# RWKV time mixing with a shared and routed top-two expert layer

A Trainium2 kernel in raw Bass, and a series of changes to it. Each change is traced through the code, then its result is given.

The kernel runs in two phases over five engine queues that only semaphores order against each other. The first phase walks `NCH` chunks of 512 tokens: it normalises them, computes the RWKV recurrence with scans, adds the residual, routes each token to two experts, and scatters normalised rows to `d_xd` and shared-expert rows to `d_xs`. The second phase walks `NB` = 2 * `NB1` blocks of 256 rows, `NB1` per expert choice: `sp` loads a block into one of 12 `xb` slots and the earlier sum into one of 12 `yb` slots, and the engines apply that block's expert and add. Blocks of the first half are scattered to `d_ys`; those of the second half are scaled, added to the rebuilt residual in `xk`, and scattered to `out`. Slots are reused once `landed` shows that the scatter which last read them has finished.

## The inputs

The reference program's inputs, by name, type and shape:

~~~text
L0_attn_x: float32 [8, 2048, 256]
L0_attn_time_decay: float32 [256]
L0_attn_time_first: float32 [256]
L0_attn_time_mix_k: float32 [1, 1, 256]
L0_attn_time_mix_v: float32 [1, 1, 256]
L0_attn_time_mix_r: float32 [1, 1, 256]
L0_attn_Wk: float32 [256, 256]
L0_attn_Wv: float32 [256, 256]
L0_attn_Wr: float32 [256, 256]
L0_attn_Wo: float32 [256, 256]
L0_ffn_router_w: float32 [256, 8]
L0_ffn_w1: float32 [8, 256, 256]
L0_ffn_w2: float32 [8, 256, 256]
L0_ffn_shared_gate_up: float32 [256, 512]
L0_ffn_shared_down: float32 [256, 256]
L0_ffn_shared_gate_w: float32 [256, 1]
~~~

## The kernel

This version passes the check below. Parts that the changes do not touch are left out, as marked.

~~~python
from contextlib import ExitStack
import concourse.bass as bass
from concourse import mybir
ALU = mybir.AluOpType
ACT = mybir.ActivationFunctionType
AX_X = mybir.AxisListType.X
F32 = mybir.dt.float32
F32R = mybir.dt.float32r
BF16 = mybir.dt.bfloat16
U32 = mybir.dt.uint32
I32 = mybir.dt.int32
P = 128
TC = 512
NT = TC // P
EPS = 1e-5
EBOUND = 2.0 ** 57
CARRY = 4
BLK = 256
XW = 272
def rwkv_moe(nc, x, decay, u_in, mix_k, mix_v, mix_r, wkT, wvT, wrT, woT, router, w1, w2,
             gate_up, down, gate_w, out):
    B, T, D = x.shape
    E = w1.shape[0]
    H = D // P
    N = B * T
    NCH = N // TC
    assert D == 256 and E == 8 and T == CARRY * TC
    RW = E + 2
    CAP = N + BLK
    C_W, C_POS, C_TOK, C_EXT = D, D + 2, D + 3, D + 4
    NEXT = XW - C_EXT
    SKIP = 2.0
    NF = N // BLK
    NB1 = NF + E - 1
    NB = 2 * NB1
    NBP = NB1 + 1
    NX = NYB = 12
    LY = 2
    LT = 6
    NPR = 4
    NPAIR = (NB1 + 1) // 2
    NJ = N // BLK
    x_v = x.rearrange("b (c j p) d -> (b c) p j d", j=NT, p=P)
    out_r = out.rearrange("b t d -> (b t) d")
    d_xd = [nc.dram_tensor(f"d_xd{s}", [E * CAP + BLK, XW], F32).ap() for s in range(2)]
    d_xs = nc.dram_tensor("d_xs", [E * CAP + BLK, D], F32).ap()
    d_ys = nc.dram_tensor("d_ys", [E * CAP + BLK, D], F32).ap()
    with ExitStack() as ctx:
        def sb(name, shape, dt=F32):
            return ctx.enter_context(nc.sbuf_tensor(name, shape, dt))
        def sem(name):
            return ctx.enter_context(nc.semaphore(name))
        weh = sb("weh", [P, E * 1024], F32R)
        wel = sb("wel", [P, E * 1024], F32R)
        wqh = sb("wqh", [P, 3, 2, H, D], F32R)
        wql = sb("wql", [P, 3, 2, H, D], F32R)
        woh = sb("woh", [P, H, D], F32R)
# ... lines 58 to 141 left out
        PS = [ctx.enter_context(nc.psum_tensor(f"PS{i}", [P, TC], F32)) for i in range(8)]
# ... lines 143 to 152 left out
        def src_mat(m):
            return m.rearrange("(a p) n -> p a n", p=P)
        def flat(t):
            return t[:, :, :].rearrange("p a t -> p (a t)")
        stage = [kk, vv, tr, dl]
        loads = [[src_mat(wkT), src_mat(wvT)], [src_mat(wrT), src_mat(woT)], [src_mat(gate_up)], [src_mat(down)]]
        NP = 6
        EORDER = list(range(E))
# ... lines 161 to 245 left out
        s_yo = [sem(f"s_yo{i}") for i in range(NYB)]
        s_yl = [sem(f"s_yl{i}") for i in range(NYB)]
        s_Tx = sem("s_Tx")
        s_xh = sem("s_xh")
        s_xl = sem("s_xl")
        s_hid = sem("s_hid")
        s_sil = sem("s_sil")
        s_w1h = sem("s_w1h")
        s_w1l = sem("s_w1l")
        s_ah = sem("s_ah")
        s_al2 = sem("s_al2")
        s_yp = sem("s_yp")
        s_y = sem("s_y")
        s_cen = sem("s_cen")
        s_sqw = sem("s_sqw")
        s_vaw = sem("s_vaw")
        s_rsw = sem("s_rsw")
        s_back = sem("s_back")
        s_backa = sem("s_backa")
        s_fin = sem("s_fin")
        R_LG, R_TOP, R_EX, R_IDX, R_IDF, R_MM = range(1, 7)
        NRO = 6
        L_POS, L_TB, L_PM, L_POSA, L_IX, L_P2, L_DST = range(1, 8)
        NPL = 7
        W_SUM, W_SG, W_CW = range(2, 5)
        NWT = 4
        NCONST = 16
        NCN = 4
        def n(c, per, k):
            return c * per + k
        def rows(t):
            return flat(t).rearrange("p (j d) -> p j d", j=NT)
        old = [t[:, :, :, :, :].rearrange("p q s a n -> p (q s a n)").bitcast(F32) for t in (wqh, wql)]
        old += [flat(t).bitcast(F32) for t in (wgh, wgl)]
        xb = [old[i // 5][:, i % 5 * 2 * XW:(i % 5 + 1) * 2 * XW] for i in range(10)] + [t[:, 0:2 * XW] for t in old[2:4]]
        xb = [t.rearrange("p (j d) -> p j d", j=2) for t in xb]
        sil = [flat(t)[:, i * 2 * D:(i + 1) * 2 * D] for t, i in ((al, 0), (be, 0), (al, 1))]
# ... lines 283 to 300 left out
        def h2n_of(m):
            return h2x if m == NCH - 1 else h2n[:, :, :]
        def ysh_of(m):
            return xin[:, :, :] if m == NCH - 1 else ysh[:, :, :]
        def landed(w):
            return s_yo[w % NYB], 32 * (w // NYB + 1)
        def on(c):
            return 0 <= c < NCH
        block = ctx.enter_context(nc.Block())
        @block.sync
        def _(sp):
            def load_weights(m):
                for i, src in enumerate(loads[m]):
                    w = src.shape[2]
                    dst = flat(stage[m])[:, i * H * w:(i + 1) * H * w]
                    sp.dma_start(dst.rearrange("p (a n) -> p a n", a=H), src).then_inc(s_wld[m], 16)
# ... lines 317 to 329 left out
            def tails():
# ... lines 331 to 340 left out
                for e in range(E):
                    r = sp.value_load(tail[0:1, 0, e:e + 1], min_val=0, max_val=E * CAP - BLK)
                    sp.dma_start(d_xd[0][bass.ds(r, BLK), :].rearrange("(p j) d -> p j d", p=P), zt).then_inc(s_tail, 16)
                    ends.append(r)
                return ends
            def shared_tails(ends):
                for r in ends:
                    sp.dma_start(d_xs[bass.ds(r, BLK), :].rearrange("(p j) d -> p j d", p=P), zt[:, :, 0:D]).then_inc(s_tail3, 16)
            def tail_2(e):
                r = sp.value_load(tail[0:1, 1, e:e + 1], min_val=0, max_val=E * CAP - BLK)
                sp.dma_start(d_xd[1][bass.ds(r, BLK), :].rearrange("(p j) d -> p j d", p=P), zt).then_inc(s_tail2, 16)
                sp.dma_start(d_ys[bass.ds(r, BLK), :].rearrange("(p j) d -> p j d", p=P), zt[:, :, 0:D]).then_inc(s_tail4, 16)
            sp.wait_ge(s_wl, NP)
            sp.dma_start(x1[:, :, :], x_v[0]).then_inc(s_xr, 16)
            for i in range(NCH + 4):
                if i % 2 == 0 and i // 2 < E:
                    raw = wel[:, i // 2 * 1024:(i // 2 + 1) * 1024].bitcast(F32)
                    if i:
                        sp.wait_ge(s_we, 32 * (i // 2))
                    for k, src in enumerate((w1[i // 2], w2[i // 2])):
                        sp.dma_start(raw[:, k * H * D:(k + 1) * H * D].rearrange("p (a n) -> p a n", a=H), src_mat(src)
                                     ).then_inc(s_we, 16)
                if 0 < i < NCH:
                    sp.wait_ge(s_nx, n(i - 1, NT, NT))
                    sp.dma_start(xin[:, :, :], x_v[i]).then_inc(s_x, 16)
                if 0 < i - 3 < NCH:
                    sp.wait_ge(s_h2, n(i - 3 - 1, NT, NT))
                    sp.dma_start(x1[:, :, :], x_v[i - 3]).then_inc(s_xr, 16)
            ends = tails()
            sp.wait_ge(s_tab, 3)
            sp.wait_ge(s_sct, 16 * 2 * NT * NCH)
            sp.wait_ge(s_tail, 16 * (E + 2))
            first_row = {}
            LATE = 20
            def load_block(b):
                if b >= NX:
                    sp.wait_ge(*landed(b - NX))
                s = b // NB1
                r = sp.value_load(tabx[0:1, s, b % NB1:b % NB1 + 1], min_val=0, max_val=E * CAP)
                first_row[b % (LT + 1)] = r
                sp.dma_start(xb[b % NX], d_xd[s][bass.ds(r, BLK), :].rearrange("(p j) d -> p j d", p=P)
                             ).then_inc(s_xb[b % NX], 16)
            def load_result(w):
                if w >= NYB:
                    sp.wait_ge(*landed(w - NYB))
                rows_in = d_xs if w < NB1 else d_ys
                sp.dma_start(yb[w % NYB], rows_in[bass.ds(first_row[w % (LT + 1)], BLK), :].rearrange("(p j) d -> p j d", p=P)
                             ).then_inc(s_yl[w % NYB], 16)
            for b in range(NB + LY):
                if b == NB1:
                    sp.wait_ge(s_tab, 5)
                    sp.wait_ge(s_tail2, 16 * E)
                if b < NB:
                    load_block(b)
                if b == LT - 2:
                    shared_tails(ends)
                if b >= LATE and (b - LATE) % 4 == 0 and (b - LATE) // 4 < E:
                    tail_2((b - LATE) // 4)
                due = [b - LY] if LY <= b < NB + LY and (b - LY) % NB1 >= LT - LY else []
                if b % NB1 == LT and b < NB:
                    due = list(range(b - LT, b - LY + 1))
                for w in due:
                    if w == 0:
                        sp.wait_ge(s_scy, 16 * NT * NCH)
                        sp.wait_ge(s_tail3, 16 * (E + 1))
                    if w == NB1:
                        sp.wait_ge(s_tail4, 16 * (E + 1))
                        for k in range(NB1 - NYB, NB1):
                            sp.wait_ge(*landed(k))
                    load_result(w)
            for w in range(NB - NYB, NB):
                sp.wait_ge(*landed(w))
        @block.gpsimd
        def _(pool):
            g = nc.gpsimd
            g.memset(ident[:, :], 0.0).then_inc(s_const, 1)
            g.memset(lowf[:, :], 1.0).then_inc(s_const, 1)
            pool.wait_ge(s_const, 2)
            g.affine_select(out=ident[:, :], in_=ident[:, :], compare_op=ALU.not_equal, fill=1.0,
                            base=0, pattern=[[-1, P]], channel_multiplier=1).then_inc(s_const, 1)
            g.affine_select(out=lowf[:, :], in_=lowf[:, :], compare_op=ALU.is_gt, fill=0.0,
                            base=0, pattern=[[1, P]], channel_multiplier=-1).then_inc(s_const, 1)
            g.memset(rwf[:, :, :], 0.0).then_inc(s_const, 1)
            g.memset(mhalf[:, :], -0.5).then_inc(s_const, 1)
            g.memset(zero[:, :], 0.0).then_inc(s_const, 1)
            g.memset(mh4[:, :], -0.5).then_inc(s_const, 1)
            g.memset(ext[:, :, :, :], 0.0).then_inc(s_const, 1)
            g.memset(oneb[:, :], 1.0).then_inc(s_const, 1)
            g.memset(ones8[:, :], 1.0).then_inc(s_const, 1)
# ... lines 430 to 441 left out
            def norm_scale(w, c, mvw, nm):
                pool.wait_ge(s_mv[w], n(c, NT, NT))
                g.tensor_scalar(var[:, w, :], mvw[:, :, 1], EPS, None, ALU.add).then_inc(s_va[w], 1)
                g.tensor_scalar(nm, mvw[:, :, 0], -1.0, None, ALU.mult).then_inc(s_va[w], 1)
                pool.wait_ge(s_va[w], n(c, 2, 2))
                g.tensor_tensor(rstd[:, w, :], var[:, w, :], mhalf[:, :], ALU.pow).then_inc(s_rs[w], 1)
                pool.wait_ge(s_rs[w], c + 1)
                g.tensor_tensor(nb[:, w, :], nm, rstd[:, w, :], ALU.mult).then_inc(s_nb[w], 1)
            def scale_in(c):
                if c:
                    pool.wait_ge(s_nx, n(c - 1, NT, NT))
                if c >= 4:
                    pool.wait_ge(s_sqh, n(c - 4, NT, NT))
                    pool.wait_ge(s_nb[2], c - 3)
                    pool.wait_ge(s_ex, n(c - 4, 2, 2))
                norm_scale(0, c, mv[:, 0, :, :], nmx[:, c % 4, :])
            def scale_o(m):
                pool.wait_ge(s_sqo, n(m, NT, NT))
                if m:
                    pool.wait_ge(s_x1, n(m - 1, NT, NT))
                g.tensor_scalar(var[:, 1, :], sq[:, 0, :], 1.0 / D, EPS, ALU.mult, ALU.add).then_inc(s_va[1], 1)
                pool.wait_ge(s_va[1], m + 1)
                g.tensor_tensor(rstd[:, 1, :], var[:, 1, :], mhalf[:, :], ALU.pow).then_inc(s_rs[1], 1)
            def scale_h2(m):
                pool.wait_ge(s_sqh, n(m, NT, NT))
                if m:
                    pool.wait_ge(s_h2, n(m - 1, NT, NT))
                g.tensor_scalar(var[:, 2, :], sq[:, 1, :], 1.0 / D, EPS, ALU.mult, ALU.add).then_inc(s_va[2], 1)
                pool.wait_ge(s_va[2], m + 1)
                g.tensor_tensor(rstd[:, 2, :], var[:, 2, :], mhalf[:, :], ALU.pow).then_inc(s_rs[2], 1)
                pool.wait_ge(s_rs[2], m + 1)
                g.tensor_tensor(nb[:, 2, :], nmx[:, m % 4, :], rstd[:, 2, :], ALU.mult).then_inc(s_nb[2], 1)
                if m >= 2:
                    pool.wait_ge(s_exc, m - 1)
                g.tensor_tensor(ext[:, m % 2, :, 0], var[:, 2, :], rstd[:, 2, :], ALU.mult).then_inc(s_ex, 1)
                g.tensor_scalar(ext[:, m % 2, :, 1], nmx[:, m % 4, :], -1.0, None, ALU.mult).then_inc(s_ex, 1)
            def scatter(m, s):
                if s == 0:
                    pool.wait_ge(s_h2, n(m, NT, NT))
                    pool.wait_ge(s_ex, n(m, 2, 2))
                    g.tensor_copy(h2n_of(m)[:, :, C_EXT:XW], ext[:, m % 2, :, :]).then_inc(s_exc, 1)
                    pool.wait_ge(s_exc, m + 1)
                pool.wait_ge(s_pl, n(m, NPL, L_DST))
                pool.wait_ge(s_wt, n(m, NWT, W_CW))
                for j in range(NT):
                    k = s * NT + j
                    g.indirect_dma_start(d_xd[s], bass.IndirectOffsetOnAxis(ap=ixs[:, m % 2, k:k + 1], axis=0),
                                         h2n_of(m)[:, j, :], None).then_inc(s_sct, 16)
            def shared_scatter(m):
                pool.wait_ge(s_pl, n(m, NPL, L_IX))
                for j in range(NT):
                    pool.wait_ge(s_ys, n(m, NT, j + 1))
                    g.indirect_dma_start(d_xs, bass.IndirectOffsetOnAxis(ap=ixs[:, m % 2, j:j + 1], axis=0),
                                         ysh_of(m)[:, j, :], None).then_inc(s_scy, 16)
            scale_in(0)
            for i in range(NCH + 6):
# ... lines 498 to 516 left out
            def rows_at(w, j, col):
                return bass.IndirectOffsetOnAxis(ap=xb[w % NX][:, j, col:col + 1].bitcast(U32), axis=0)
            def sums_out(w):
                pool.wait_ge(s_y, 2 * (w + 1))
                for j in range(2):
                    g.indirect_dma_start(d_ys, rows_at(w, j, C_POS), yb[w % NYB][:, j, :], None,
                                         bounds_check=E * CAP - 1, oob_is_err=False).then_inc(s_yo[w % NYB], 16)
            def last_scale(q):
                many = min(2, NB1 - 2 * q)
                at = slice(0, 2 * many)
                pool.wait_ge(s_sqw, 2 * (2 * q + many))
                if q >= NPR:
                    pool.wait_ge(s_fin, 4 * (q - NPR + 1))
                g.tensor_scalar(varw[:, q % NPR, at], sqw[:, q % NPR, at], 1.0 / D, EPS, ALU.mult, ALU.add).then_inc(s_vaw, 1)
                pool.wait_ge(s_vaw, q + 1)
                g.tensor_tensor(rsw[:, q % NPR, at], varw[:, q % NPR, at], mh4[:, at], ALU.pow).then_inc(s_rsw, 1)
            def tokens_out(v):
                w = NB1 + v
                pool.wait_ge(s_fin, 2 * (v + 1))
                for j in range(2):
                    g.indirect_dma_start(out_r, rows_at(w, j, C_TOK), yb[w % NYB][:, j, :], None,
                                         bounds_check=N - 1, oob_is_err=False).then_inc(s_yo[w % NYB], 16)
            for w in range(NB1):
                sums_out(w)
# ... lines 541 to 547 left out
        def _(act):
            A = nc.scalar
            copy = A.copy
            def all_of(t):
                return t[:, :, :].rearrange("p a n -> p (a n)")
            A.preload_act_table_set("natural_log_exp_and_others")
            def high_mix(i, t):
                act.wait_ge(s_tmp, 4 * (i + 1))
                copy(wqh[:, i, :, :, :].rearrange("p s a n -> p (s a n)"), flat(t)[:, 0:4 * D]).then_inc(s_wh, 1)
            def experts_high(es):
                act.wait_ge(s_cen, NCN * (E + 1))
                for e in es:
                    cols = slice(e * 1024, (e + 1) * 1024)
                    copy(weh[:, cols], wel[:, cols].bitcast(F32)).then_inc(s_wh, 1)
            def k_out(i):
                if i:
                    act.wait_ge(s_scn, n(i - 1, 2, 2))
                for a in range(H):
                    act.wait_ge(s_pk, n(i, 2, a + 1))
                    copy(kk[:, a, :], pK[a][:, :]).then_inc(s_k, 1)
            def v_out(i):
                if i:
                    act.wait_ge(s_bv, i)
                    act.wait_ge(s_ev, i)
                for a in range(H):
                    act.wait_ge(s_pv, n(i, 2, a + 1))
                    copy(vv[:, a, :], pV[a][:, :]).then_inc(s_v, 1)
            def x_normed(c):
# ... lines 576 to 579 left out
                for j in range(NT):
                    A.activation(nx[:, j, :], xin[:, j, :], ACT.Identity, bias=nb[:, 0, j:j + 1],
                                 scale=rstd[:, 0, j:j + 1]).then_inc(s_nx, 1)
            def shared_out(m):
                act.wait_ge(s_wt, n(m, NWT, W_SG))
                if 0 < m < NCH - 1:
                    act.wait_ge(s_scy, 16 * NT * m)
                for j in range(NT):
                    act.wait_ge(s_dn, n(m, 2, j // 2 + 1))
                    A.activation(ysh_of(m)[:, j, :], pN[j // 2][:, (j % 2) * D:(j % 2 + 1) * D], ACT.Copy,
                                 scale=ssum[:, m % 2, 1, j:j + 1]).then_inc(s_ys, 1)
            def beta(i):
                act.wait_ge(s_dl, i + 1)
# ... lines 593 to 597 left out
                act.wait_ge(s_rel, n(i, 2, 2))
                A.activation(be[:, :, :], be[:, :, :], ACT.Exp, scale=-1.0).then_inc(s_be, 1)
            def alpha(i):
                act.wait_ge(s_dl, i + 1)
# ... lines 602 to 604 left out
                for a in range(H):
                    A.activation(al[:, a, :], dl[:, a, :], ACT.Relu, bias=posw[:, a:a + 1]).then_inc(s_rla, 1)
                act.wait_ge(s_rla, n(i, 2, 2))
                A.activation(al[:, :, :], al[:, :, :], ACT.Exp, scale=-1.0).then_inc(s_al, 1)
            def own_exp(i):
                act.wait_ge(s_dl, i + 1)
                first = int(i % CARRY == 0)
                for a in range(H):
                    A.activation(ee[:, a, first:TC], dl[:, a, first:TC], ACT.Exp, bias=vec[:, 3, a:a + 1]
                                 ).then_inc(s_E, 1)
# ... lines 615 to 639 left out
            def o_tile(j):
                return pO[j // 2][:, (j % 2) * D:(j % 2 + 1) * D]
# ... lines 642 to 667 left out
            def r_tanh(i):
                if i:
                    act.wait_ge(s_q, i)
                for a in range(H):
                    act.wait_ge(s_pr, n(i, 2, a + 1))
                    A.activation(tr[:, a, :], pR[a][:, :], ACT.Tanh, scale=0.5).then_inc(s_tr, 1)
            def gate(m):
                if m:
                    act.wait_ge(s_shl, n(m - 1, 2, 2))
                for f in range(H):
                    act.wait_ge(s_gt, n(m, 2, f + 1))
                    A.activation(hf[:, f, :], pG[f][:, :], ACT.Silu).then_inc(s_hs, 1)
            def gate_weight(m):
                act.wait_ge(s_ro, n(m, NRO, R_LG))
                if m:
                    act.wait_ge(s_wt, n(m - 1, NWT, W_SUM))
                A.activation(sgt[:, :], lg[:, :, E], ACT.Exp, scale=-1.0).then_inc(s_sg, 1)
            def routed_exps(m):
                act.wait_ge(s_ro, n(m, NRO, R_EX))
                if m:
                    act.wait_ge(s_wt, n(m - 1, NWT, W_CW))
                A.activation(pw[:, :, :], ex[:, :, :], ACT.Exp).then_inc(s_pw, 1)
            def reciprocal(i):
                act.wait_ge(s_den, i + 1)
                A.activation(be[:, :, :], be[:, :, :], ACT.Ln).then_inc(s_ln, 1)
                act.wait_ge(s_ln, i + 1)
                A.activation(be[:, :, :], be[:, :, :], ACT.Exp, scale=-1.0).then_inc(s_r0, 1)
            def shared_high(m):
                if m:
                    act.wait_ge(s_dn, n(m - 1, 2, 2))
                act.wait_ge(s_mul, n(m, 2, 2))
                copy(shh[:, :, :], hf[:, :, :]).then_inc(s_shh, 1)
            def rw_high(i):
                if i:
                    act.wait_ge(s_O, n(i - 1, 2, 2))
                act.wait_ge(s_rw, i + 1)
                copy(rkh[:, :, :], ee[:, :, 0:TC]).then_inc(s_rkh, 1)
# ... lines 705 to 772 left out
                if on(i - 3) and i - 3 != NCH - 1:
                    squares_h2(i - 3)
                if i == NCH + 2:
                    experts_high(EORDER[6:E])
                if on(i - 5):
                    shared_out(i - 5)
            A.preload_act_table(ACT.Silu)
            act.wait_ge(s_tab, 3)
            def last_squares(v):
                w, q, k = NB1 + v, v // 2, v % 2
                if q >= NPR:
                    act.wait_ge(s_vaw, q - NPR + 1)
                act.wait_ge(s_y, 2 * (w + 1))
                for j in range(2):
                    if 2 * v + j >= 2:
                        act.wait_ge(s_sqw, 2 * v + j - 1)
                    A.activation(sqo[:, 0, j, :], yb[w % NYB][:, j, :], ACT.Square,
                                 accum_out=sqw[:, q % NPR, 2 * k + j:2 * k + j + 1]).then_inc(s_sqw, 1)
            def back_second(v):
                w = NB1 + v
                act.wait_ge(s_xb[w % NX], 16 * (w // NX + 1))
                if v >= 4:
                    act.wait_ge(s_fin, 2 * (v - 3))
                A.activation(xk[v % 4][:, 1, :], xb[w % NX][:, 1, 0:D], ACT.Identity, bias=xb[w % NX][:, 1, C_EXT + 1:C_EXT + 2],
                             scale=xb[w % NX][:, 1, C_EXT:C_EXT + 1]).then_inc(s_backa, 1)
            for t in range(NB + 4):
                if t < NB:
                    if t == NB1:
                        act.wait_ge(s_tab, 5)
                    act.wait_ge(s_Tx, t + 1)
                    if t >= 2:
                        act.wait_ge(s_hid, t - 1)
                    copy(xTh[t % 2], PS[t % 2][:, :]).then_inc(s_xh, 1)
                    base = act.value_load(tabp[0:1, t // NB1, t % NB1:t % NB1 + 1], min_val=0, max_val=(E - 1) * 1024)
                    copy(w1h[t % 2], weh[:, bass.ds(base, H * D)]).then_inc(s_w1h, 1)
                u = t - 1
                if 0 <= u < NB:
                    act.wait_ge(s_hid, u + 1)
                    if u >= 3:
                        act.wait_ge(s_al2, u - 2)
                    A.activation(sil[u % 3], hidB[u % 3][:, :], ACT.Silu).then_inc(s_sil, 1)
                    act.wait_ge(s_sil, u + 1)
                    if u >= 3:
                        act.wait_ge(s_yp, u - 2)
                    copy(aTh[u % 3], sil[u % 3]).then_inc(s_ah, 1)
                if t - 4 >= NB1:
                    last_squares(t - 4 - NB1)
                    back_second(t - 4 - NB1)
        @block.vector
        def _(dve):
            V = nc.vector
            temp = (al, be, ee)
            def mix(i):
                dve.wait_ge(s_wld[i // 2], 32)
                src = flat(stage[i // 2])[:, (i % 2) * H * D:(i % 2 + 1) * H * D]
                for s in range(2):
                    for a in range(H):
                        m = vec[:, i, a:a + 1] if s == 0 else omm[:, i, a:a + 1]
                        V.tensor_scalar(flat(temp[i])[:, (s * H + a) * D:(s * H + a + 1) * D],
                                        src[:, a * D:(a + 1) * D], m, None, ALU.mult).then_inc(s_tmp, 1)
            def low_part(lo, src, hi):
                V.tensor_tensor(lo, src, hi.bitcast(F32), ALU.subtract).then_inc(s_wl, 1)
            def all_of(t):
                return t[:, :, :].rearrange("p a n -> p (a n)")
            def centred(k, rows_of):
                if k:
                    dve.wait_ge(s_cen, NCN * k)
                V.tensor_reduce(wom[:, :], rows_of, AX_X, ALU.add).then_inc(s_cen, 1)
                dve.wait_ge(s_cen, n(k, NCN, 1))
                V.tensor_scalar(wom[:, :], wom[:, :], 1.0 / D, None, ALU.mult).then_inc(s_cen, 1)
                dve.wait_ge(s_cen, n(k, NCN, 2))
                for a in range(H):
                    V.tensor_scalar(rows_of[:, a, :], rows_of[:, a, :], wom[:, a:a + 1], None, ALU.subtract
                                    ).then_inc(s_cen, 1)
            def expert_centred(e):
                dve.wait_ge(s_we, 32 * (e + 1))
                raw = wel[:, e * 1024 + H * D:(e + 1) * 1024].bitcast(F32)
                centred(e + 1, raw.rearrange("p (a n) -> p a n", a=H))
            def low_mix(i):
                dve.wait_ge(s_wh, i + 1)
                low_part(wql[:, i, :, :, :].rearrange("p s a n -> p (s a n)"), flat(temp[i])[:, 0:4 * D],
                         wqh[:, i, :, :, :].rearrange("p s a n -> p (s a n)"))
            def experts_low(es):
                for e in es:
                    cols = slice(e * 1024, (e + 1) * 1024)
                    dve.wait_ge(s_wh, 7 + EORDER.index(e))
                    low_part(wel[:, cols], wel[:, cols].bitcast(F32), weh[:, cols])
# ... lines 860 to 870 left out
            def stats_in(c):
                dve.wait_ge(s_x, 16 * (c + 1))
                stats(0, c, lambda j: xin[:, j, :])
            def o_tile(j):
                return pO[j // 2][:, (j % 2) * D:(j % 2 + 1) * D]
            def running_max(i):
# ... lines 877 to 888 left out
                for a in range(H):
                    dve.wait_ge(s_k, n(i, 2, a + 1))
                    V.tensor_tensor_scan(ee[:, a, 1:TC + 1], negw[:, a:a + 1].to_broadcast([P, TC]),
                                         kk[:, a, :], ee[:, a, 0:1], ALU.add, ALU.max).then_inc(s_pm, 1)
            def step_up(i):
                dve.wait_ge(s_pm, n(i, 2, 2))
                if i:
                    dve.wait_ge(s_rw, i)
                V.tensor_copy(pc[:, :], ee[:, :, TC]).then_inc(s_pc, 1)
                V.tensor_tensor(dl[:, :, :], kk[:, :, :], ee[:, :, 0:TC], ALU.subtract).then_inc(s_dl, 1)
            def residual(m):
                dve.wait_ge(s_O, n(m, 2, 2))
                dve.wait_ge(s_xr, 16 * (m + 1))
                dve.wait_ge(s_rs[1], m + 1)
                for j in range(NT):
                    V.scalar_tensor_tensor(out=x1[:, j, :], in0=o_tile(j), scalar=rstd[:, 1, j:j + 1],
                                           in1=x1[:, j, :], op0=ALU.mult, op1=ALU.add).then_inc(s_x1, 1)
            def sums(i):
                dve.wait_ge(s_be, i + 1)
                dve.wait_ge(s_al, i + 1)
                for a in range(H):
                    V.tensor_tensor_scan(st[:, 0, a, 1:TC + 1], al[:, a, :], be[:, a, :], st[:, 0, a, 0:1],
                                         ALU.mult, ALU.add).then_inc(s_scb, 1)
            def weighed(i):
                dve.wait_ge(s_be, i + 1)
                dve.wait_ge(s_v, n(i, 2, 2))
                V.tensor_tensor(kk[:, :, :], be[:, :, :], vv[:, :, :], ALU.mult).then_inc(s_bv, 1)
            def weighed_sums(i):
                dve.wait_ge(s_al, i + 1)
                dve.wait_ge(s_bv, i + 1)
                for a in range(H):
                    V.tensor_tensor_scan(st[:, 1, a, 1:TC + 1], al[:, a, :], kk[:, a, :], st[:, 1, a, 0:1],
                                         ALU.mult, ALU.add).then_inc(s_scn, 1)
            def denominator(i):
                dve.wait_ge(s_E, n(i, 2, 2))
# ... lines 924 to 928 left out
                V.scalar_tensor_tensor(out=be[:, :, :], in0=ee[:, :, 0:TC], scalar=EBOUND, in1=st[:, 0, :, 0:TC],
                                       op0=ALU.min, op1=ALU.add).then_inc(s_den, 1)
            def own_value(i):
                dve.wait_ge(s_v, n(i, 2, 2))
# ... lines 933 to 938 left out
            def numerator(i):
                dve.wait_ge(s_ev, i + 1)
                dve.wait_ge(s_scn, n(i, 2, 2))
                V.tensor_tensor(dl[:, :, :], dl[:, :, :], st[:, 1, :, 0:TC], ALU.add).then_inc(s_num, 1)
            def turned_low(c):
                if c:
# ... lines 945 to 956 left out
            def h2_low(m):
                for a in range(H):
                    dve.wait_ge(s_h2h, n(m, 2, a + 1))
                    V.tensor_tensor(h2l[:, a, :], pT2[a][:, :], h2h[:, a, :].bitcast(F32), ALU.subtract
                                    ).then_inc(s_h2l, 1)
# ... lines 962 to 1026 left out
            def gated(i):
                dve.wait_ge(s_num, i + 1)
                dve.wait_ge(s_tr, n(i, 2, 2))
                V.scalar_tensor_tensor(out=dl[:, :, :], in0=tr[:, :, :], scalar=1.0, in1=dl[:, :, :],
                                       op0=ALU.add, op1=ALU.mult).then_inc(s_q, 1)
            def receptance(i):
                dve.wait_ge(s_r0, i + 1)
                dve.wait_ge(s_q, i + 1)
                V.tensor_tensor(ee[:, :, 0:TC], be[:, :, :], dl[:, :, :], ALU.mult).then_inc(s_rw, 1)
            def receptance_low(i):
                dve.wait_ge(s_rkh, i + 1)
                if i:
                    dve.wait_ge(s_O, n(i - 1, 2, 2))
                V.tensor_tensor(rkl[:, :, :], ee[:, :, 0:TC], rkh[:, :, :].bitcast(F32), ALU.subtract).then_inc(s_rkl, 1)
            def shared(m):
                for f in range(H):
                    dve.wait_ge(s_hs, n(m, 2, f + 1))
                    dve.wait_ge(s_up, n(m, 2, f + 1))
                    V.tensor_tensor(hf[:, f, :], hf[:, f, :], pU[f][:, :], ALU.mult).then_inc(s_mul, 1)
            def shared_low(m):
                dve.wait_ge(s_shh, m + 1)
                if m:
                    dve.wait_ge(s_dn, n(m - 1, 2, 2))
                for f in range(H):
                    V.tensor_tensor(shl[:, f, :], hf[:, f, :], shh[:, f, :].bitcast(F32), ALU.subtract
                                    ).then_inc(s_shl, 1)
            stats_in(0)
            dve.wait_ge(s_vec, 16 * 5)
            V.tensor_scalar(omm[:, :, :], vec[:, 0:3, :], -1.0, 1.0, ALU.mult, ALU.add).then_inc(s_prep, 1)
            dve.wait_ge(s_aprep, 1)
            V.tensor_scalar(negw[:, :], posw[:, :], -1.0, None, ALU.mult).then_inc(s_prep, 1)
            dve.wait_ge(s_prep, 2)
            mix(0)
# ... lines 1060 to 1065 left out
            wo_in = flat(vv)[:, H * D:2 * H * D].rearrange("p (a n) -> p a n", a=H)
            V.tensor_reduce(wom[:, :], wo_in, AX_X, ALU.add).then_inc(s_prep, 1)
            dve.wait_ge(s_prep, 3)
            V.tensor_scalar(wom[:, :], wom[:, :], 1.0 / D, None, ALU.mult).then_inc(s_prep, 1)
            dve.wait_ge(s_prep, 4)
            for a in range(H):
# ... lines 1072 to 1078 left out
            V.tensor_copy(tok[:, :], toki[:, :]).then_inc(s_prep, 1)
            V.tensor_scalar(iot2[:, :], ioti[:, :], float(BLK), None, ALU.mult).then_inc(s_tb0, 1)
            dve.wait_ge(s_wh, 4)
            low_part(all_of(wol), x1[:, 0:2, :].rearrange("p j d -> p (j d)"), all_of(woh))
# ... lines 1083 to 1091 left out
            def counted():
                dve.wait_ge(s_pl, NCH * NPL)
                V.tensor_copy(tail[:, :, :], tb[:, :, :]).then_inc(s_tab, 1)
                V.tensor_tensor(cnt[:, :, :], tb[:, :, :], iotac[:, :].unsqueeze(1).to_broadcast([P, 2, E]), ALU.subtract).then_inc(s_tb, 1)
            for i in range(NCH + 5):
                if on(i - 5):
# ... lines 1098 to 1141 left out
            def blocks_of(h):
                V.tensor_tensor(bigj[h], cnt[:, h, :].unsqueeze(2).to_broadcast([P, E, NJ]),
                                iot2[:, 0:NJ].unsqueeze(1).to_broadcast([P, E, NJ]), ALU.is_gt).then_inc(s_tb, 1)
                dve.wait_ge(s_tb, n(h, NTB, 2))
                V.tensor_reduce(nbk[:, h, :], bigj[h], AX_X, ALU.add).then_inc(s_tb, 1)
                dve.wait_ge(s_tb, n(h, NTB, 3))
            def ends_of(h):
                V.tensor_tensor_scan(cum[:, h, :], ones8[:, :], nbk[:, h, :], zero[:, 0:1], ALU.mult, ALU.add).then_inc(s_tb, 1)
                V.tensor_scalar(wstep[:, h, :], nbk[:, h, :], -float(BLK), float(CAP), ALU.mult, ALU.add).then_inc(s_tb, 1)
                dve.wait_ge(s_tb, n(h, NTB, 5))
                V.tensor_tensor(big[h], iotb[:, :].unsqueeze(2).to_broadcast([P, NBP, E]),
                                cum[:, h, :].unsqueeze(1).to_broadcast([P, NBP, E]), ALU.is_ge).then_inc(s_tb, 1)
                dve.wait_ge(s_tb, n(h, NTB, 6))
            def experts_of(h):
                V.tensor_reduce(tbf[:, 0, h, :], big[h], AX_X, ALU.add).then_inc(s_tb, 1)
                dve.wait_ge(s_tb, n(h, NTB, 7))
                V.tensor_tensor(big[h], big[h], wstep[:, h, :].unsqueeze(1).to_broadcast([P, NBP, E]), ALU.mult
                                ).then_inc(s_tb, 1)
                dve.wait_ge(s_tb, n(h, NTB, 8))
            def starts_of(h):
                V.tensor_reduce(tbf[:, 1, h, :], big[h], AX_X, ALU.add).then_inc(s_tb, 1)
                dve.wait_ge(s_tb, n(h, NTB, 9))
                V.tensor_tensor(tbf[:, 1, h, :], tbf[:, 1, h, :], iot2[:, :], ALU.add).then_inc(s_tb, 1)
                V.tensor_scalar(tabp[:, h, :], tbf[:, 0, h, :], float(E - 1), 1024.0, ALU.min, ALU.mult).then_inc(s_tab, 1)
                dve.wait_ge(s_tb, n(h, NTB, 10))
                V.tensor_scalar(tabx[:, h, :], tbf[:, 1, h, :], float(E * CAP), None, ALU.min).then_inc(s_tab, 1)
            NTB = 9
            dve.wait_ge(s_shl, n(NCH - 1, 2, 2))
            dve.wait_ge(s_tb, 1)
            dve.wait_ge(s_tb0, 1)
            blocks_of(0)
            ends_of(0)
            experts_of(0)
            starts_of(0)
            dve.wait_ge(s_tab, 3)
            def y_out(w):
                dve.wait_ge(s_yp, w + 1)
                dve.wait_ge(s_yl[w % NYB], 16 * (w // NYB + 1))
                col = C_W + w // NB1
                for j in range(2):
                    t = yb[w % NYB][:, j, :]
                    V.scalar_tensor_tensor(out=t, in0=outB[w % 3][:, j * D:(j + 1) * D], scalar=xb[w % NX][:, j, col:col + 1],
                                           in1=t, op0=ALU.mult, op1=ALU.add).then_inc(s_y, 1)
            def back(v):
                w = NB1 + v
                if v >= 4:
                    dve.wait_ge(s_fin, 2 * (v - 3))
                V.tensor_scalar(xk[v % 4][:, 0, :], xb[w % NX][:, 0, 0:D], xb[w % NX][:, 0, C_EXT:C_EXT + 1], xb[w % NX][:, 0, C_EXT + 1:C_EXT + 2],
                                ALU.mult, ALU.add).then_inc(s_back, 1)
            def final(v):
                w, q, k = NB1 + v, v // 2, v % 2
                dve.wait_ge(s_rsw, q + 1)
                dve.wait_ge(s_back, v + 1)
                dve.wait_ge(s_backa, v + 1)
                for j in range(2):
                    t = yb[w % NYB][:, j, :]
                    V.scalar_tensor_tensor(out=t, in0=t, scalar=rsw[:, q % NPR, 2 * k + j:2 * k + j + 1],
                                           in1=xk[v % 4][:, j, :], op0=ALU.mult, op1=ALU.add).then_inc(s_fin, 1)
            for t in range(NB + 6):
                if t == 5:
                    dve.wait_ge(s_sct, 16 * 2 * NT * NCH)
                    blocks_of(1)
                if t == 7:
                    ends_of(1)
                if t == 9:
                    experts_of(1)
                if t == 11:
                    starts_of(1)
                if t == NB1:
                    dve.wait_ge(s_tab, 5)
                if t < NB:
                    dve.wait_ge(s_xh, t + 1)
                    if t >= 2:
                        dve.wait_ge(s_hid, t - 1)
                    V.tensor_tensor(xTl[t % 2], PS[t % 2][:, :], xTh[t % 2].bitcast(F32), ALU.subtract).then_inc(s_xl, 1)
                    base = dve.value_load(tabp[0:1, t // NB1, t % NB1:t % NB1 + 1], min_val=0, max_val=(E - 1) * 1024)
                    V.tensor_copy(w1l[t % 2], wel[:, bass.ds(base, H * D)]).then_inc(s_w1l, 1)
                u = t - 1
                if 0 <= u < NB:
                    dve.wait_ge(s_ah, u + 1)
                    if u >= 3:
                        dve.wait_ge(s_yp, u - 2)
                    V.tensor_tensor(aTl[u % 3], sil[u % 3], aTh[u % 3].bitcast(F32), ALU.subtract).then_inc(s_al2, 1)
                if 0 <= t - 3 < NB:
                    y_out(t - 3)
# ... lines 1227 to 1231 left out
        def _(pe):
            mm_ = nc.tensor.matmul
            def transposes(src, a, bank, done):
                for j in range(NT):
                    ins = nc.tensor.transpose(bank[a][:, j * P:(j + 1) * P], src[:, j, a * P:(a + 1) * P], ident[:, :])
                ins.then_inc(done, 1)
            def product(out_ap, terms, first=True, last=True):
                todo = []
                for (lh, ll), (rh, rl) in terms:
                    todo += [(lh, rh), (lh, rl), (ll, rh)]
                for k, (l, r) in enumerate(todo):
                    ins = mm_(out_ap, l, r, start=(k == 0), stop=(k == len(todo) - 1))
                return ins
            def free(*uses):
                for c, s, per, k in uses:
                    if on(c):
                        pe.wait_ge(s, n(c, per, k))
                        return
            def tokens_product(bank, half, hi, lo, wh, wl):
                for j in (2 * half, 2 * half + 1):
                    at = slice(j * P, (j + 1) * P)
                    ins = product(bank[half][:, (j % 2) * D:(j % 2 + 1) * D],
                                  [((hi[:, f, at], lo[:, f, at]), (wh[:, f, :], wl[:, f, :])) for f in range(H)])
                return ins
            def down(m, half):
                if m == 0:
                    pe.wait_ge(s_wl, 6)
                pe.wait_ge(s_shh, m + 1)
                pe.wait_ge(s_shl, n(m, 2, 2))
                tokens_product(pN, half, shh, shl, wdh, wdl).then_inc(s_dn, 1)
            def out_product(m, half):
                if m == 0:
                    pe.wait_ge(s_wl, 4)
                pe.wait_ge(s_rkh, m + 1)
                pe.wait_ge(s_rkl, m + 1)
                tokens_product(pO, half, rkh, rkl, woh, wol).then_inc(s_O, 1)
# ... lines 1268 to 1276 left out
            def T1(c, a):
                pe.wait_ge(s_nx, n(c, NT, NT))
                transposes(nx, a, pT1, s_T1)
            def T2(m, a):
                pe.wait_ge(s_h2, n(m, NT, NT))
                transposes(h2n_of(m), a, pT2, s_T2)
# ... lines 1283 to 1303 left out
            def ranks(m):
                pe.wait_ge(s_ro, n(m, NRO, R_MM))
                W = 2 * NT * E
# ... lines 1307 to 1432 left out
_VECTORS = ["L0_attn_time_decay", "L0_attn_time_first", "L0_attn_time_mix_k", "L0_attn_time_mix_v",
            "L0_attn_time_mix_r"]
_TURNED = ["L0_attn_Wk", "L0_attn_Wv", "L0_attn_Wr", "L0_attn_Wo"]
_FFN = ["L0_ffn_router_w", "L0_ffn_w1", "L0_ffn_w2", "L0_ffn_shared_gate_up", "L0_ffn_shared_down",
        "L0_ffn_shared_gate_w"]
def kernel(**inputs):
# ... lines 1439 to 1444 left out
    for name in ["L0_attn_x"] + _VECTORS + _TURNED + _FFN:
# ... lines 1446 to 1448 left out
        args.append(nc.dram_tensor(f"in_{name}", a.shape, _mybir.dt.from_np(a.dtype), kind="ExternalInput").ap())
    shape = arrays["in_L0_attn_x"].shape
    out = nc.dram_tensor("out", shape, _mybir.dt.float32, kind="ExternalOutput").ap()
# ... lines 1452 to 1455 left out
~~~

## The check

Each version is built for the chip and then run in the instruction-level simulator with its race detector on. The run must end, and the outputs must be finite and agree with the reference within bounds. A version can fail by a data race (a PSUM bank conflict among them), a semaphore race, a deadlock, NaN or inf, wrong values, a read of memory that it has not written, or a refusal by the build. The simulator fills memory that was never written with NaN and refuses most reads of bytes that still belong to an earlier tile.

## Change 1, to the kernel above

~~~diff
--- before.py
+++ after.py
@@ -35,8 +35,7 @@
     NB = 2 * NB1
     NBP = NB1 + 1
     NX = NYB = 12
-    LY = 2
-    LT = 6
+    LY = 5
     NPR = 4
     NPAIR = (NB1 + 1) // 2
     NJ = N // BLK
@@ -371,20 +370,19 @@
             sp.wait_ge(s_sct, 16 * 2 * NT * NCH)
             sp.wait_ge(s_tail, 16 * (E + 2))
             first_row = {}
-            LATE = 20
             def load_block(b):
                 if b >= NX:
                     sp.wait_ge(*landed(b - NX))
                 s = b // NB1
                 r = sp.value_load(tabx[0:1, s, b % NB1:b % NB1 + 1], min_val=0, max_val=E * CAP)
-                first_row[b % (LT + 1)] = r
+                first_row[b % (LY + 1)] = r
                 sp.dma_start(xb[b % NX], d_xd[s][bass.ds(r, BLK), :].rearrange("(p j) d -> p j d", p=P)
                              ).then_inc(s_xb[b % NX], 16)
             def load_result(w):
                 if w >= NYB:
                     sp.wait_ge(*landed(w - NYB))
                 rows_in = d_xs if w < NB1 else d_ys
-                sp.dma_start(yb[w % NYB], rows_in[bass.ds(first_row[w % (LT + 1)], BLK), :].rearrange("(p j) d -> p j d", p=P)
+                sp.dma_start(yb[w % NYB], rows_in[bass.ds(first_row[w % (LY + 1)], BLK), :].rearrange("(p j) d -> p j d", p=P)
                              ).then_inc(s_yl[w % NYB], 16)
             for b in range(NB + LY):
                 if b == NB1:
@@ -392,22 +390,19 @@
                     sp.wait_ge(s_tail2, 16 * E)
                 if b < NB:
                     load_block(b)
-                if b == LT - 2:
+                if b == 1:
                     shared_tails(ends)
-                if b >= LATE and (b - LATE) % 4 == 0 and (b - LATE) // 4 < E:
-                    tail_2((b - LATE) // 4)
-                due = [b - LY] if LY <= b < NB + LY and (b - LY) % NB1 >= LT - LY else []
-                if b % NB1 == LT and b < NB:
-                    due = list(range(b - LT, b - LY + 1))
-                for w in due:
-                    if w == 0:
+                if 3 <= b < 3 + E:
+                    tail_2(b - 3)
+                if b >= LY:
+                    if b == LY:
                         sp.wait_ge(s_scy, 16 * NT * NCH)
                         sp.wait_ge(s_tail3, 16 * (E + 1))
-                    if w == NB1:
+                    if b - LY == NB1:
                         sp.wait_ge(s_tail4, 16 * (E + 1))
-                        for k in range(NB1 - NYB, NB1):
-                            sp.wait_ge(*landed(k))
-                    load_result(w)
+                        for w in range(NB1 - NYB, NB1):
+                            sp.wait_ge(*landed(w))
+                    load_result(b - LY)
             for w in range(NB - NYB, NB):
                 sp.wait_ge(*landed(w))
         @block.gpsimd
@@ -474,7 +469,7 @@
                 if m >= 2:
                     pool.wait_ge(s_exc, m - 1)
                 g.tensor_tensor(ext[:, m % 2, :, 0], var[:, 2, :], rstd[:, 2, :], ALU.mult).then_inc(s_ex, 1)
-                g.tensor_scalar(ext[:, m % 2, :, 1], nmx[:, m % 4, :], -1.0, None, ALU.mult).then_inc(s_ex, 1)
+                g.tensor_copy(ext[:, m % 2, :, 1], nmx[:, m % 4, :]).then_inc(s_ex, 1)
             def scatter(m, s):
                 if s == 0:
                     pool.wait_ge(s_h2, n(m, NT, NT))
@@ -788,13 +783,6 @@
                         act.wait_ge(s_sqw, 2 * v + j - 1)
                     A.activation(sqo[:, 0, j, :], yb[w % NYB][:, j, :], ACT.Square,
                                  accum_out=sqw[:, q % NPR, 2 * k + j:2 * k + j + 1]).then_inc(s_sqw, 1)
-            def back_second(v):
-                w = NB1 + v
-                act.wait_ge(s_xb[w % NX], 16 * (w // NX + 1))
-                if v >= 4:
-                    act.wait_ge(s_fin, 2 * (v - 3))
-                A.activation(xk[v % 4][:, 1, :], xb[w % NX][:, 1, 0:D], ACT.Identity, bias=xb[w % NX][:, 1, C_EXT + 1:C_EXT + 2],
-                             scale=xb[w % NX][:, 1, C_EXT:C_EXT + 1]).then_inc(s_backa, 1)
             for t in range(NB + 4):
                 if t < NB:
                     if t == NB1:
@@ -817,7 +805,6 @@
                     copy(aTh[u % 3], sil[u % 3]).then_inc(s_ah, 1)
                 if t - 4 >= NB1:
                     last_squares(t - 4 - NB1)
-                    back_second(t - 4 - NB1)
         @block.vector
         def _(dve):
             V = nc.vector
@@ -1186,13 +1173,13 @@
                 w = NB1 + v
                 if v >= 4:
                     dve.wait_ge(s_fin, 2 * (v - 3))
-                V.tensor_scalar(xk[v % 4][:, 0, :], xb[w % NX][:, 0, 0:D], xb[w % NX][:, 0, C_EXT:C_EXT + 1], xb[w % NX][:, 0, C_EXT + 1:C_EXT + 2],
-                                ALU.mult, ALU.add).then_inc(s_back, 1)
+                for j in range(2):
+                    V.tensor_scalar(xk[v % 4][:, j, :], xb[w % NX][:, j, 0:D], xb[w % NX][:, j, C_EXT:C_EXT + 1], xb[w % NX][:, j, C_EXT + 1:C_EXT + 2],
+                                    ALU.mult, ALU.subtract).then_inc(s_back, 1)
             def final(v):
                 w, q, k = NB1 + v, v // 2, v % 2
                 dve.wait_ge(s_rsw, q + 1)
-                dve.wait_ge(s_back, v + 1)
-                dve.wait_ge(s_backa, v + 1)
+                dve.wait_ge(s_back, 2 * (v + 1))
                 for j in range(2):
                     t = yb[w % NYB][:, j, :]
                     V.scalar_tensor_tensor(out=t, in0=t, scalar=rsw[:, q % NPR, 2 * k + j:2 * k + j + 1],
~~~

This change gives `sp` a uniform lag of `LY = 5` and issues `tail_2` earlier, moves `back_second`'s half into `back`, and stores `nmx` un-negated in `ext`, which `back` subtracts. Two things are to be checked: whether `sp`'s waits order every row load after the writes it needs without blocking on work that needs later loads, and whether `ext`'s sign and `s_back`'s count agree across producer and consumers.

`load_block(b)` stores key `b % 6` and `load_result(b - LY)` reads key `(b - 5) % 6`; blocks b - 5 to b are six consecutive numbers, so the entry is intact. `tail_2` runs at b = 3 to 10, behind the wait on `s_tab` 3 that covers `tail`, and its eight DMAs into `d_xd[1]` give the `16 * E` = 128 of `s_tail2` awaited at b = `NB1`.

At b = `NB1` + 5, `sp` awaits the last 12 blocks' scatters into `d_ys`. Their results were requested by b = `NB1` + 4, and `y_out(NB1 - 1)` runs at t = `NB1` + 2, on blocks already loaded. Later, `load_block(b)` awaits block b - 12; the `last_scale` calls ahead of its scatter in gpsimd's queue need at most block b - 9, whose result was requested at b - 4. At b = 5 the waits on `s_scy` and `s_tail3`, which cover `d_xs`, come after `shared_tails` at b = 1. No wait needs a later load.

`norm_scale` multiplies the mean by -1.0 into `nmx`, so `ext` holds minus the mean and `ALU.subtract` adds the mean back. `s_ex` still rises twice per chunk. `back` raises `s_back` twice per v, and `final` awaits `2 * (v + 1)`. Both halves of `xk` come from `back`, behind `s_fin` for `final(v - 4)`.

Verdict: it passes the check.

Result: the version passed the check.

## Change 2, on top of change 1

This one passes the check and is taken as given; a later change starts from it.

~~~diff
--- before.py
+++ after.py
@@ -35,7 +35,8 @@
     NB = 2 * NB1
     NBP = NB1 + 1
     NX = NYB = 12
-    LY = 5
+    LY = 2
+    LT = 6
     NPR = 4
     NPAIR = (NB1 + 1) // 2
     NJ = N // BLK
@@ -260,7 +261,6 @@
         s_vaw = sem("s_vaw")
         s_rsw = sem("s_rsw")
         s_back = sem("s_back")
-        s_backa = sem("s_backa")
         s_fin = sem("s_fin")
         R_LG, R_TOP, R_EX, R_IDX, R_IDF, R_MM = range(1, 7)
         NRO = 6
~~~

## Change 3, on top of change 2

~~~diff
--- before.py
+++ after.py
@@ -261,6 +261,7 @@
         s_vaw = sem("s_vaw")
         s_rsw = sem("s_rsw")
         s_back = sem("s_back")
+        s_backa = sem("s_backa")
         s_fin = sem("s_fin")
         R_LG, R_TOP, R_EX, R_IDX, R_IDF, R_MM = range(1, 7)
         NRO = 6
@@ -370,12 +371,13 @@
             sp.wait_ge(s_sct, 16 * 2 * NT * NCH)
             sp.wait_ge(s_tail, 16 * (E + 2))
             first_row = {}
+            LATE = 20
             def load_block(b):
                 if b >= NX:
                     sp.wait_ge(*landed(b - NX))
                 s = b // NB1
                 r = sp.value_load(tabx[0:1, s, b % NB1:b % NB1 + 1], min_val=0, max_val=E * CAP)
-                first_row[b % (LY + 1)] = r
+                first_row[b % (LT + 1)] = r
                 sp.dma_start(xb[b % NX], d_xd[s][bass.ds(r, BLK), :].rearrange("(p j) d -> p j d", p=P)
                              ).then_inc(s_xb[b % NX], 16)
             def load_result(w):
@@ -469,7 +471,7 @@
                 if m >= 2:
                     pool.wait_ge(s_exc, m - 1)
                 g.tensor_tensor(ext[:, m % 2, :, 0], var[:, 2, :], rstd[:, 2, :], ALU.mult).then_inc(s_ex, 1)
-                g.tensor_copy(ext[:, m % 2, :, 1], nmx[:, m % 4, :]).then_inc(s_ex, 1)
+                g.tensor_scalar(ext[:, m % 2, :, 1], nmx[:, m % 4, :], -1.0, None, ALU.mult).then_inc(s_ex, 1)
             def scatter(m, s):
                 if s == 0:
                     pool.wait_ge(s_h2, n(m, NT, NT))
@@ -783,6 +785,13 @@
                         act.wait_ge(s_sqw, 2 * v + j - 1)
                     A.activation(sqo[:, 0, j, :], yb[w % NYB][:, j, :], ACT.Square,
                                  accum_out=sqw[:, q % NPR, 2 * k + j:2 * k + j + 1]).then_inc(s_sqw, 1)
+            def back_second(v):
+                w = NB1 + v
+                act.wait_ge(s_xb[w % NX], 16 * (w // NX + 1))
+                if v >= 4:
+                    act.wait_ge(s_fin, 2 * (v - 3))
+                A.activation(xk[v % 4][:, 1, :], xb[w % NX][:, 1, 0:D], ACT.Identity, bias=xb[w % NX][:, 1, C_EXT + 1:C_EXT + 2],
+                             scale=xb[w % NX][:, 1, C_EXT:C_EXT + 1]).then_inc(s_backa, 1)
             for t in range(NB + 4):
                 if t < NB:
                     if t == NB1:
@@ -805,6 +814,7 @@
                     copy(aTh[u % 3], sil[u % 3]).then_inc(s_ah, 1)
                 if t - 4 >= NB1:
                     last_squares(t - 4 - NB1)
+                    back_second(t - 4 - NB1)
         @block.vector
         def _(dve):
             V = nc.vector
@@ -1173,13 +1183,13 @@
                 w = NB1 + v
                 if v >= 4:
                     dve.wait_ge(s_fin, 2 * (v - 3))
-                for j in range(2):
-                    V.tensor_scalar(xk[v % 4][:, j, :], xb[w % NX][:, j, 0:D], xb[w % NX][:, j, C_EXT:C_EXT + 1], xb[w % NX][:, j, C_EXT + 1:C_EXT + 2],
-                                    ALU.mult, ALU.subtract).then_inc(s_back, 1)
+                V.tensor_scalar(xk[v % 4][:, 0, :], xb[w % NX][:, 0, 0:D], xb[w % NX][:, 0, C_EXT:C_EXT + 1], xb[w % NX][:, 0, C_EXT + 1:C_EXT + 2],
+                                ALU.mult, ALU.add).then_inc(s_back, 1)
             def final(v):
                 w, q, k = NB1 + v, v // 2, v % 2
                 dve.wait_ge(s_rsw, q + 1)
-                dve.wait_ge(s_back, 2 * (v + 1))
+                dve.wait_ge(s_back, v + 1)
+                dve.wait_ge(s_backa, v + 1)
                 for j in range(2):
                     t = yb[w % NYB][:, j, :]
                     V.scalar_tensor_tensor(out=t, in0=t, scalar=rsw[:, q % NPR, 2 * k + j:2 * k + j + 1],
~~~

This change restores `s_backa`, `back_second`, the negated `ext` column and the adding `back`, defines `LATE`, and makes `load_block` index `first_row` modulo `LT + 1`. Two things are to be checked: whether `final` waits for both writers of `xk[v % 4]` and the sign matches at every use, and whether `load_result(w)` reads the `first_row` entry that `load_block(w)` stored.

`ext` column 1 is `nmx` times -1.0, and `nmx` is minus the mean, so the column holds the mean. `back` adds it with `ALU.mult, ALU.add` and `back_second` adds it as bias. Each raises its own semaphore once per v, on half 0 and half 1 of `xk[v % 4]`, and `final` waits for `s_back` and `s_backa` at v + 1. Both writers also wait for `s_fin` at 2 * (v - 3) before reuse. This place holds.

With `LT` = 6, `load_block(b)` stores `first_row[b % (LT + 1)]`, key `b % 7`. `load_result(w)` still reads `first_row[w % (LY + 1)]`, and `LY` is 2, so its key is `w % 3`. For w = 0, 1, 2 the keys agree. At b = 5, w = 3 reads key 0, which holds the start row of block 0; block 3's is under key 3. The keys agree only when w modulo 21 is 0, 1 or 2.

So `yb[3]` receives block 0's rows of `d_xs`. `y_out(3)` adds block 3's expert output to them, and `sums_out(3)` scatters the sum to block 3's positions in `d_ys`. Tokens carry other tokens' partial sums, and the output values are wrong.

Verdict: it gives wrong values.

Result: the version gave wrong values.

~~~text
output 0 (8, 2048, 256): relative error 6.399e-01 (under 2e-2 is asked for); farthest at (7, 149, 104): 4.332548141479492 for -1.588392972946167
~~~

## Change 4, on top of change 1

~~~diff
--- before.py
+++ after.py
@@ -260,7 +260,6 @@
         s_vaw = sem("s_vaw")
         s_rsw = sem("s_rsw")
         s_back = sem("s_back")
-        s_backa = sem("s_backa")
         s_fin = sem("s_fin")
         R_LG, R_TOP, R_EX, R_IDX, R_IDF, R_MM = range(1, 7)
         NRO = 6
@@ -1171,8 +1170,6 @@
                                            in1=t, op0=ALU.mult, op1=ALU.add).then_inc(s_y, 1)
             def back(v):
                 w = NB1 + v
-                if v >= 4:
-                    dve.wait_ge(s_fin, 2 * (v - 3))
                 for j in range(2):
                     V.tensor_scalar(xk[v % 4][:, j, :], xb[w % NX][:, j, 0:D], xb[w % NX][:, j, C_EXT:C_EXT + 1], xb[w % NX][:, j, C_EXT + 1:C_EXT + 2],
                                     ALU.mult, ALU.subtract).then_inc(s_back, 1)
~~~

This change deletes the semaphore `s_backa` and removes from `back` its wait on `s_fin` before it writes `xk[v % 4]`. Two things are to be checked: whether some remaining wait or order makes `final(v - 4)` finish reading `xk[v % 4]` before `back(v)` overwrites it, and whether no remaining code refers to `s_backa`.

`back(4)` and `final(0)` share `xk[0]`. `final(0)` reads both halves as `in1` and raises `s_fin`; `back(4)` overwrites them. In the version it starts from, `back(4)` waited for `s_fin` 2, raised only by the vector engine's own `final`, so `final(0)` stands first in that queue.

The remaining waiters on `s_fin` are on gpsimd. `last_scale` waits only from q = 4, and its `s_rsw` is awaited by `final(8)`. `tokens_out(0)` raises `s_yo`, which `sp` awaits through `landed(NB1)` before loading block `NB1` + 12, whereas `back(4)` handles block `NB1` + 4. The last wait on `s_back` before `back(4)` is the one in `final(0)`; it covers the writes of `back(0)`, not the reads of `final(0)`, which come after it. So no semaphore carries `final(0)` to the write of `xk[0][:, 0, :]` in `back(4)`: a data race. VectorE's queue is a strict FIFO, and the Trainium skill's page "VectorE: DVE Perf Modes" measures same-engine damage for a read after a write; here the detector's rule is what breaks.

`s_backa` was raised by `back_second` and awaited in `final`; the version it starts from has dropped both, so the deletion is harmless.

Verdict: it fails with a data race.

Result: the version failed with a data race.

~~~text
RaceCondition: Single-core race (core 0)
WRITE(ysh) without proper synchronization with prior op READ(ysh) which is DVE instruction #2480, but this WRITE is only synchronized with DVE instructions through #2474.
Prior Instruction I-21081 : DVE TensorScalarPtr wait:S[s_back]>=2 out=[dt.float32@x1_set+512:[[1024, 128], [1, 256]]] in=[dt.float32@x1_set+512:[[1024, 128], [1, 256]], dt.float32@rsw_set:[[16, 128], [1, 1]], dt.float32@ysh_set:[[1024, 128], [1, 256]]] op0=AluOpType.mult reverse0=False op1=AluOpType.add reverse1=False apply_transpose=False is_tensor_scalar_addr=False is_scalar_tensor_tensor=True is_tensor_tensor_scan=False negate_second_output=False  update:S[s_fin]++1
[cut]
~~~

## Change 5, to the kernel above

~~~diff
--- before.py
+++ after.py
@@ -1186,13 +1186,13 @@
                 w = NB1 + v
                 if v >= 4:
                     dve.wait_ge(s_fin, 2 * (v - 3))
-                V.tensor_scalar(xk[v % 4][:, 0, :], xb[w % NX][:, 0, 0:D], xb[w % NX][:, 0, C_EXT:C_EXT + 1], xb[w % NX][:, 0, C_EXT + 1:C_EXT + 2],
-                                ALU.mult, ALU.add).then_inc(s_back, 1)
+                for j in range(2):
+                    V.tensor_scalar(xk[v % 4][:, j, :], xb[w % NX][:, j, 0:D], xb[w % NX][:, j, C_EXT:C_EXT + 1], xb[w % NX][:, j, C_EXT + 1:C_EXT + 2],
+                                    ALU.mult, ALU.subtract).then_inc(s_back, 1)
             def final(v):
                 w, q, k = NB1 + v, v // 2, v % 2
                 dve.wait_ge(s_rsw, q + 1)
-                dve.wait_ge(s_back, v + 1)
-                dve.wait_ge(s_backa, v + 1)
+                dve.wait_ge(s_back, 2 * (v + 1))
                 for j in range(2):
                     t = yb[w % NYB][:, j, :]
                     V.scalar_tensor_tensor(out=t, in0=t, scalar=rsw[:, q % NPR, 2 * k + j:2 * k + j + 1],
~~~

This change makes `back` compute both halves of `xk[v % 4]` on the vector engine with a subtraction, and `final` wait on `s_back` alone. Two things are to be checked: whether the sign that `scale_h2` stores in `ext` suits a subtraction of column `C_EXT + 1`, and whether every write to `xk[v % 4][:, 1, :]`, `back_second`'s included, is ordered against the other accesses.

`scale_h2` is untouched and stores `nmx` times -1.0 in `ext`. `norm_scale` makes `nmx` minus the mean, so column `C_EXT + 1` holds the mean. `back` now ends in `ALU.mult, ALU.subtract`, which leaves its rows short by twice the mean. That is a fault of value, and values are compared only after a run that ends.

`back(0)` now also writes `xk[0][:, 1, :]` on the vector engine, raising `s_back`. The scalar engine still calls `back_second(0)`, which writes the same `xk[0][:, 1, :]` and raises `s_backa`. Before that write the scalar engine waits in `last_squares(0)` for `s_y`, raised by `y_out(NB1)`, which stands ahead of `back(0)` in the vector engine's queue, and in `back_second` for the load's `s_xb`; neither covers `back(0)`. `back(0)` in turn waits for nothing from the scalar engine, since its `s_fin` wait begins at v = 4.

The two writes are therefore unordered, and the detector stops the run at this pair, before any comparison. `final` has also lost its wait on `s_backa`, the semaphore that the scalar engine's write raises. On a chip the half would hold whichever sign was written last.

Verdict: it fails with a data race.

Result: the version failed with a data race.

~~~text
RaceCondition: Single-core race (core 0)
WRITE(ysh) without proper synchronization with prior op WRITE(ysh) which is DVE instruction #2458, but this WRITE is only synchronized with DVE instructions through #2456.
Prior Instruction I-21209 : DVE TensorScalarPtr out=[dt.float32@ysh_set+256:[[1024, 128], [1, 256]]] in=[dt.float32@wgl_set+272:[[1024, 128], [1, 256]], dt.float32@wgl_set+532:[[1024, 128], [1, 1]], dt.float32@wgl_set+533:[[1024, 128], [1, 1]]] op0=AluOpType.mult reverse0=False op1=AluOpType.subtract reverse1=False apply_transpose=False is_tensor_scalar_addr=False is_scalar_tensor_tensor=False is_tensor_tensor_scan=False negate_second_output=False  update:S[s_back]++1
[cut]
~~~
